# A change to a kernel

A Trainium2 kernel in raw Bass. Each change is traced through the code before it is run; then its result is given, and at the end why.

## The inputs

From the reference program:

~~~python
kernel_name = 'mk_flamingo_gated_d4_seqx_r8_3a62a4'
~~~

The reference program's inputs, by name, type and shape:

~~~text
x: float32 [16, 128, 256]
ctx_2048: float32 [16, 128, 256]
mask_Bx1xSxS_fk0: float32 [16, 1, 128, 128]
mask_BxS2_ik0: int32 [16, 128]
g_xattn: float32 [4]
g_ffn: float32 [4]
L0_xattn_Wq: float32 [128, 128]
L0_xattn_bq: float32 [128]
L0_xattn_Wk: float32 [32, 128]
L0_xattn_bk: float32 [32]
L0_xattn_Wv: float32 [32, 128]
L0_xattn_bv: float32 [32]
L0_xattn_Wo: float32 [128, 128]
L0_xattn_bo: float32 [128]
L0_ffn_gate_w: float32 [8, 256]
L0_ffn_expert_fc1: float32 [8, 176, 256]
L0_ffn_expert_fc2: float32 [8, 176, 256]
L0_ffn_expert_proj: float32 [8, 256, 176]
L0_ffn_shared_fc1: float32 [704, 256]
L0_ffn_shared_fc2: float32 [704, 256]
L0_ffn_shared_proj: float32 [256, 704]
L0_ffn_shared_gate_w: float32 [1, 256]
L1_xattn_Wq: float32 [256, 256]
L1_xattn_Wk: float32 [256, 256]
L1_xattn_Wv: float32 [256, 256]
L1_xattn_Wo: float32 [256, 256]
L1_xattn_gate: float32 [1, 32, 1, 1]
L1_ffn_gate_up_proj: float32 [4, 256, 512]
L1_ffn_down_proj: float32 [4, 256, 256]
L2_xattn_Wq: float32 [256, 256]
L2_xattn_bq: float32 [256]
L2_xattn_Wk: float32 [256, 256]
L2_xattn_bk: float32 [256]
L2_xattn_Wv: float32 [256, 256]
L2_xattn_bv: float32 [256]
L2_xattn_Wo: float32 [256, 256]
L2_xattn_bo: float32 [256]
L2_xattn_ln_gamma: float32 [256]
L2_xattn_ln_beta: float32 [256]
L2_xattn_residual_scale: float32 []
L2_ffn_w_gate: float32 [832, 256]
L2_ffn_w_up: float32 [832, 256]
L2_ffn_w_down: float32 [256, 832]
L3_xattn_Wq: float32 [256, 2048]
L3_xattn_Wk: float32 [256, 512]
L3_xattn_Wv: float32 [256, 512]
L3_xattn_Wo: float32 [2048, 256]
L3_xattn_q_norm_w: float32 [128]
L3_xattn_k_norm_w: float32 [128]
L3_ffn_gate_w: float32 [64, 256]
L3_ffn_gate_up_proj: float32 [64, 256, 192]
L3_ffn_down_proj: float32 [64, 96, 256]
L3_ffn_shared_gate_w: float32 [192, 256]
L3_ffn_shared_up_w: float32 [192, 256]
L3_ffn_shared_down_w: float32 [256, 192]
~~~

## The kernel

This version passes the check below. Parts that the changes do not touch are left out, as marked.

~~~python
from contextlib import ExitStack
import numpy as np
import concourse.bass as bass
from concourse import mybir
F32 = mybir.dt.float32
BF16 = mybir.dt.bfloat16
U32 = mybir.dt.uint32
I32 = mybir.dt.int32
ALU = mybir.AluOpType
ACT = mybir.ActivationFunctionType
AXX = mybir.AxisListType.X
P = 128
NB = 16
S = 128
D = 256
KD = D // P
BANK = 512
BLK = 4
NBLK = NB // BLK
# ... lines 20 to 50 left out
    def up(self, by=1):
        self.total += by
        return self.sem, by
    def now(self):
        return self.sem, self.total
    def at(self, n):
        return self.sem, self.base + n
class Arena:
    def __init__(self, tensor, lo, hi):
        self.tensor, self.at, self.hi = tensor, lo, hi
# ... lines 61 to 72 left out
class Machine:
    def __init__(self, nc, A, out):
# ... lines 75 to 80 left out
        self.X = [self.x_all[:, b * D:(b + 1) * D] for b in range(NB)]
# ... lines 82 to 86 left out
        self.stats = [keep.f32(16) for _ in range(6)]
    def mark(self, name):
        if name not in self.marks:
            self.marks[name] = Mark(self.nc, name)
        mark = self.marks[name]
        mark.base = mark.total
        return mark
# ... lines 94 to 97 left out
def setup(m):
# ... lines 99 to 107 left out
    sp.dma_start(m.X[0], A["x"][0]).then_inc(*m.x_first.up(16))
    sp.dma_start(m.x_all[:, D:BLK * D].rearrange("p (b d) -> p b d", b=BLK - 1), A["x"][1:BLK].rearrange("b s d -> s b d")).then_inc(*m.x_in[0].up(16))
# ... lines 110 to 120 left out
def load_x_block(m, i):
    lo = i * BLK
    m.nc.sync.dma_start(m.x_all[:, lo * D:(lo + BLK) * D].rearrange("p (b d) -> p b d", b=BLK),
                        m.A["x"][lo:lo + BLK].rearrange("b s d -> s b d")).then_inc(*m.x_in[i].up(16))
def ln_stats(m, src, n, var_ready, ring=None):
    ring = ring or m.stats
    dve, chain, s = m.nc.vector, m.chain, ring[n % len(ring)]
    dve.bn_stats(s[:, 0:6], src).then_inc(*chain.up())
    dve.wait_ge(*chain.now())
    dve.bn_aggr(s[:, 6:8], s[:, 0:6]).then_inc(*chain.up())
    dve.wait_ge(*chain.now())
    dve.tensor_scalar(s[:, 8:9], s[:, 7:8], 1.0, EPS_LN, ALU.mult, ALU.add).then_inc(*var_ready.up())
def ln_root(m, n, var_ready, rstd_ready, ring=None):
    ring = ring or m.stats
    pool, s = m.nc.gpsimd, ring[n % len(ring)]
    pool.wait_ge(*var_ready.at(n + 1))
    pool.tensor_tensor(s[:, 8:9], s[:, 8:9], m.half_neg, ALU.pow).then_inc(*rstd_ready.up())
def ln_apply(m, src, dst, n, rstd_ready, ring=None):
    ring = ring or m.stats
    dve, s = m.nc.vector, ring[n % len(ring)]
    dve.wait_ge(*rstd_ready.at(n + 1))
    return dve.tensor_scalar(dst, src, s[:, 6:7], s[:, 8:9], ALU.subtract, ALU.mult)
# ... lines 143 to 170 left out
def l0_attention(m):
# ... lines 172 to 179 left out
    xn_t = [early.f32(T0) for _ in range(3)]
# ... lines 181 to 210 left out
    var_ready, rstd_ready, xn_ready = m.mark("var_ready"), m.mark("rstd_ready"), m.mark("xn_ready")
# ... lines 212 to 218 left out
    top_split, top_turned, top_kept = m.mark("sums_ready"), m.mark("sums_turned"), m.mark("xt_kept")
    valued, av_kept, av_turned, av_read = m.mark("valued"), m.mark("av_scaled"), m.mark("av_summed"), m.mark("av_read")
    out_turned, out_kept, projected, proj_read = m.mark("xn_turned"), m.mark("normed"), m.mark("projected"), m.mark("proj_read")
# ... lines 222 to 244 left out
    def pe_queries(b):
        if b >= 3:
            pe.wait_ge(*ctx_kept.at(b + 1))
        pe.wait_ge(*xn_ready.at(b + 1))
        pe.matmul(q_bank(b)[:, 0:T0], wq, xn_t[b % 3], start=True, stop=True)
        pe.matmul(q_bank(b)[:, T0:2 * T0], wqp, xn_t[b % 3], start=True, stop=True).then_inc(*q_made.up())
# ... lines 251 to 409 left out
    def dve_norm_stats(b):
        dve.wait_ge(*(m.x_in[b // BLK].at(16) if b else m.x_first_in))
        ln_stats(m, m.X[b], b, var_ready)
    def dve_norm(b):
        if b >= 3:
            dve.wait_ge(*q_made.at(b - 2))
        ln_apply(m, m.X[b], xn_t[b % 3], b, rstd_ready).then_inc(*xn_ready.up())
# ... lines 417 to 448 left out
    def dve_split_top(b):
# ... lines 450 to 456 left out
        dve.tensor_tensor(top_rest, top, hi, ALU.subtract).then_inc(*chain.up())
# ... lines 458 to 460 left out
        dve.tensor_tensor(lo, top_rest, mid, ALU.subtract).then_inc(*top_split.up())
# ... lines 462 to 475 left out
    def dve_program():
# ... lines 477 to 480 left out
        for b in range(3):
            dve_norm_stats(b)
        for b in range(3):
            dve_norm(b)
# ... lines 485 to 503 left out
        for u in range(LAST):
# ... lines 505 to 517 left out
            if b + 3 < NB:
                if i == 0:
                    dve_norm_stats(b + 3)
                if i == 2:
                    dve_norm(b + 3)
# ... lines 523 to 533 left out
            if u == LAST - 11:
                ffn.dve_norm_stats(0)
            if u == LAST - 9:
                ffn.dve_norm(0)
# ... lines 538 to 649 left out
    def pool_queries_rest(b):
        q_a, q_b, _, _ = rope_room(b)
        pool.wait_ge(*q_hi.at(b + 1))
        pool.tensor_tensor(q_b, q_a, qpart[b % 2][:, 0], ALU.subtract).then_inc(*q_rest.up())
    def pool_queries_lo(b):
        pool.wait_ge(*q_mid.at(b + 1))
        pool.tensor_tensor(qpart[b % 2][:, 2], rope_room(b)[1], qpart[b % 2][:, 1], ALU.subtract).then_inc(*q_lo.up())
    def pool_keys_rest(b):
        _, _, k_a, k_b = rope_room(b)
        pool.wait_ge(*k_hi.at(b + 1))
        pool.tensor_tensor(k_b[0:32], k_a[0:32], kpart[b % 2][:, 0], ALU.subtract).then_inc(*k_rest.up())
    def pool_keys_lo(b):
        pool.wait_ge(*k_mid.at(b + 1))
        pool.tensor_tensor(kpart[b % 2][:, 2], rope_room(b)[3][0:32], kpart[b % 2][:, 1], ALU.subtract).then_inc(*k_lo.up())
    def pool_add(b):
        pool.wait_ge(*proj_read.at(b + 1))
        pool.tensor_tensor(m.X[b], m.X[b], y_t[b % 2], ALU.add).then_inc(*x_done.up())
    def pool_clear_stack(i):
        pool.memset(q_raw[i], 0.0).then_inc(*stacks_cleared.up())
    def pool_program():
        for i in range(3):
            pool_clear_stack(i)
        for b in range(3):
            ln_root(m, b, var_ready, rstd_ready)
# ... lines 674 to 678 left out
        for u in range(LAST):
# ... lines 680 to 682 left out
            if b + 3 < NB:
                if i == 0:
                    ln_root(m, b + 3, var_ready, rstd_ready)
# ... lines 686 to 770 left out
def l0_ffn(m, ahead, room, wide):
# ... lines 772 to 776 left out
    xn = ahead.f32(BLK * D)
    xt_t = [split_cols(ahead.f32(KD * BANK), KD) for _ in range(2)]
    small = [ahead.f32(400) for _ in range(2)]
    cs_t = [ahead.bf16(BLK * 96) for _ in range(2)]
# ... lines 781 to 785 left out
    var_ready, rstd_ready, xn_ready = m.mark("f_var"), m.mark("f_rstd"), m.mark("xq_ready")
    xn_turned, xt_kept = m.mark("xq_turned"), m.mark("xq_kept")
# ... lines 788 to 798 left out
    def cuts(blk):
        r, at, got = small[blk % 2], 0, {}
        for name, n in (("logit", 9), ("prob", 8), ("top", 8), ("comb", 9), ("eq", 8), ("index", 8), ("mx", 1), ("sum", 1), ("tmp", 9), ("idx", 8)):
            got[name] = r[:, at:at + BLK * n]
            if name == "idx":
                got[name] = got[name].bitcast(U32)
            got[name] = got[name].rearrange("p (b n) -> p b n", b=BLK)
            at += BLK * n
        return got
    def bc8(a):
        return a.broadcast_to([P, BLK, E0])
    def pe_turn_x(blk, k):
        pe.wait_ge(*xn_ready.at(BLK * (blk + 1)))
        if k:
            pe.wait_ge(*xt_kept.at(2 * blk + 1))
        elif blk:
            pe.wait_ge(*ct_ready.at(blk))
        for i in range(BLK):
            last = pe.transpose(pro_bank[:, i * P:(i + 1) * P], xn[:, i * D + k * P:i * D + (k + 1) * P], m.ident)
        last.then_inc(*xn_turned.up())
    def pe_router(blk):
        pe.wait_ge(*xt_kept.at(2 * blk + 2))
        for i in range(BLK):
# ... lines 822 to 824 left out
    def pe_turn_combine(blk):
        pe.wait_ge(*cs_ready.at(blk + 1))
        pb = pro_bank.bitcast(BF16)[0:96, 0:BANK]
        for i in range(BLK):
            last = pe.transpose(pb[:, i * P:(i + 1) * P], cs_t[blk % 2][:, 96 * i:96 * i + 96], m.ident_bf)
        last.then_inc(*cs_turned.up())
    def pe_up(v):
        blk, f = divmod(v, NF0)
        M, fs = rows[f], slice(f * P, f * P + rows[f])
        if f == 0:
            pe.wait_ge(*xt_kept.at(2 * blk + 2))
# ... lines 836 to 842 left out
        blk, f = divmod(v, NF0)
# ... lines 844 to 848 left out
    def pe_down(v):
        blk, f = divmod(v, NF0)
# ... lines 851 to 856 left out
        for i in range(BLK):
# ... lines 858 to 879 left out
    def dve_norm_stats(blk):
        dve.wait_ge(*m.x_l0a.at(BLK * (blk + 1)))
        for i in range(BLK):
            ln_stats(m, m.X[blk * BLK + i], blk * BLK + i, var_ready)
    def dve_norm(blk):
        if blk:
            dve.wait_ge(*xn_turned.at(2 * blk))
        for i in range(BLK):
            n = blk * BLK + i
            ln_apply(m, m.X[n], xn[:, i * D:(i + 1) * D], n, rstd_ready).then_inc(*xn_ready.up())
    def dve_router_logits(blk):
        c, chain = cuts(blk), m.chain
        dve.wait_ge(*gate_made.at(blk + 1))
        dve.tensor_copy(c["logit"], pro_bank[:, 0:16 * BLK].rearrange("p (b n) -> p b n", b=BLK)[:, :, 0:9]).then_inc(*logits_read.up())
# ... lines 894 to 896 left out
        dve.tensor_tensor(c["prob"], c["logit"][:, :, 0:8], bc8(c["mx"]), ALU.subtract).then_inc(*gate_read.up())
    def dve_router_top(blk):
# ... lines 899 to 906 left out
        for i in range(BLK):
            dve.max(c["top"][:, i], c["prob"][:, i]).then_inc(*chain.up())
        dve.wait_ge(*chain.now())
        for i in range(BLK):
# ... lines 911 to 913 left out
    def dve_router_combine(blk):
# ... lines 915 to 917 left out
        iob = iota8.unsqueeze(1).broadcast_to([P, BLK, E0])
# ... lines 919 to 928 left out
    def dve_router_split(blk):
        c, chain = cuts(blk), m.chain
        c4 = cs_t[blk % 2].rearrange("p (b i w) -> p b i w", b=BLK, i=3)
# ... lines 932 to 936 left out
        dve.tensor_tensor(c["tmp"], c["comb"], c4[:, :, 0, 0:9], ALU.subtract).then_inc(*chain.up())
# ... lines 938 to 940 left out
        dve.tensor_tensor(c4[:, :, 2, 0:9], c["tmp"], c4[:, :, 1, 0:9], ALU.subtract).then_inc(*cs_ready.up())
# ... lines 942 to 948 left out
        M, h, th, up = rows[f], h_t[v % 3], th_t[v % 3], up_bank[v % 2]
# ... lines 950 to 958 left out
    def dve_add(blk):
        xs = m.x_all[:, blk * BLK * D:(blk + 1) * BLK * D]
# ... lines 961 to 969 left out
    def dve_program():
        for v in range(2, NV + 1):
# ... lines 972 to 976 left out
            if blk + 1 < NBLK:
                if f == 2:
                    dve_norm_stats(blk + 1)
                if f == 3:
                    dve_norm(blk + 1)
# ... lines 982 to 991 left out
    def act_keep_x(blk, k):
        act.wait_ge(*xn_turned.at(2 * blk + k + 1))
        if blk >= 2:
            act.wait_ge(*upped.at(NF0 * (blk - 1)))
        act.activation(xt_t[blk % 2][:, k], pro_bank, ACT.Copy).then_inc(*xt_kept.up())
# ... lines 997 to 1016 left out
    def pool_roots(blk):
        for n in range(blk * BLK, blk * BLK + BLK):
            ln_root(m, n, var_ready, rstd_ready)
    def pool_program():
        for blk in range(1, NBLK):
# ... lines 1022 to 1038 left out
    stage.dve_clear, stage.dve_norm_stats, stage.dve_norm, stage.dve_select_weights = dve_clear, dve_norm_stats, dve_norm, dve_select_weights
# ... lines 1040 to 1065 left out
def l1_attention(m):
# ... lines 1067 to 1103 left out
    var_ready, rstd_ready, xn_ready = m.mark("var_ready"), m.mark("rstd_ready"), m.mark("xn_ready")
    xn_turned, xt_kept = m.mark("xn_turned"), m.mark("xt_kept")
# ... lines 1106 to 1146 left out
    def pe_turn_x(pair):
        pe_take_pro(xt_kept, pair + 1)
        pe.wait_ge(*xn_ready.at(PAIR * (pair + 1)))
# ... lines 1150 to 1152 left out
        last.then_inc(*xn_turned.up())
    def pe_queries(pair):
        pe_take_pro(q_read, pair + 1)
        pe.wait_ge(*xt_kept.at(pair + 1))
# ... lines 1157 to 1233 left out
        for at, work in ((-26, pe_adapter_keys), (-24, pe_turn_x), (-22, pe_queries), (-16, pe_keys)):
# ... lines 1235 to 1237 left out
        for at, i, work in ((-4, 0, pe_turn_top), (-2, 0, pe_values), (4, 1, pe_turn_top), (7, 1, pe_values), (18, 0, pe_project_out), (29, 1, pe_project_out)):
# ... lines 1239 to 1276 left out
    def dve_norm_stats(pair):
        for i in range(PAIR):
            n = PAIR * pair + i
            ln_stats(m, m.X[n], n, var_ready)
    def dve_norm(pair):
        if pair:
            dve.wait_ge(*xn_turned.at(pair))
        for i in range(PAIR):
            n = PAIR * pair + i
            ln_apply(m, m.X[n], xn[:, i * D:(i + 1) * D], n, rstd_ready).then_inc(*xn_ready.up())
    def dve_rope(pair, made, cos, sin, bank_read, roped, parts_before):
# ... lines 1288 to 1297 left out
        dve.tensor_tensor(v2[0], v2[0], m2[0], ALU.subtract).then_inc(*roped.up())
# ... lines 1299 to 1326 left out
    def dve_split_top(b):
# ... lines 1328 to 1334 left out
        dve.tensor_tensor(top_rest, top, hi, ALU.subtract).then_inc(*chain.up())
# ... lines 1336 to 1338 left out
        dve.tensor_tensor(lo, top_rest, mid, ALU.subtract).then_inc(*top_split.up())
# ... lines 1340 to 1356 left out
    def dve_add(b):
        dve.wait_ge(*projected.at(b + 1))
        dve.scalar_tensor_tensor(m.X[b], pro_bank[:, 0:D], m.gates[:, 1:2], m.X[b], ALU.mult, ALU.add).then_inc(*x_done.up())
    def dve_pro_slot(g):
        for at, work in ((-28, dve_norm_stats), (-26, dve_norm), (-21, dve_rope_queries), (-15, dve_rope_keys)):
            pair = in_pair(g, at)
            if pair and not (pair == 1 and work is dve_norm_stats):
                work(pair)
        for at, i, work in ((-6, 0, dve_mask), (2, 1, dve_mask), (19, 0, dve_add), (30, 1, dve_add)):
# ... lines 1366 to 1368 left out
    def dve_program():
        dve.wait_ge(*m.x_l0f.at(NBLK))
        dve_norm_stats(0)
        dve_norm(0)
        dve_norm_stats(1)
# ... lines 1374 to 1405 left out
    def act_keep_x(pair):
        act.wait_ge(*xn_turned.at(pair + 1))
        if pair >= 2:
            act.wait_ge(*v_made.at(2 * pair - 2))
        act.activation(xt_t[pair % 2], split_cols(pro_bank, KD), ACT.Copy).then_inc(*xt_kept.up())
# ... lines 1411 to 1442 left out
        for at, work in ((-25, act_keep_adapter), (-23, act_keep_x)):
# ... lines 1444 to 1446 left out
        for i, at in enumerate((-24, -20, -14)):
# ... lines 1448 to 1453 left out
        for at, i, work in ((-3, 0, act_keep_top), (-1, 0, act_values), (5, 1, act_keep_top), (8, 1, act_values)):
# ... lines 1455 to 1476 left out
    def pool_rest(n):
        pool.wait_ge(*p_hi.at(n + 1))
        pool.tensor_tensor(tmp, val, split_cols(part_t[n % 2], 3)[:, 0], ALU.subtract).then_inc(*p_rest.up())
    def pool_lo(n):
        pool.wait_ge(*p_mid.at(n + 1))
        pool.tensor_tensor(split_cols(part_t[n % 2], 3)[:, 2], tmp, split_cols(part_t[n % 2], 3)[:, 1], ALU.subtract).then_inc(*p_lo.up())
# ... lines 1483 to 1493 left out
    def pool_roots(pair):
        for i in range(PAIR):
            ln_root(m, PAIR * pair + i, var_ready, rstd_ready)
# ... lines 1497 to 1500 left out
        for i, at in enumerate((-24, -20, -14)):
# ... lines 1502 to 1524 left out
        sp.dma_start(mask_t[b % 2], A["mask1"][b]).then_inc(*mask_in[b % 2].up(16))
    def sp_store_parts(pair, kind):
        n = 3 * pair + KINDS.index(kind)
        p5 = part_t[n % 2].rearrange("p (i c b n) -> p i c b n", i=3, c=KD, b=PAIR)
        sp.wait_ge(*p_lo.at(n + 1))
        for t in range(PAIR):
            for c in range(KD):
                dst = parts_dram[kind][pair * PAIR + t, :, c * P:(c + 1) * P, :].rearrange("i r t -> r i t")
                sp.dma_start(dst, p5[:, :, c, t, :]).then_inc(*parts_out[n % 2].up(16))
    def sp_load_stack(b, kind):
        n = 3 * (b // PAIR) + KINDS.index(kind)
        ring = 2 if kind == "k" else 3
        if b >= ring and kind == "k":
            sp.wait_ge(*scored.at(4 * (b - 2) + 4))
        elif b >= ring:
            sp.wait_ge(*turned.at(16 * (b - 3) + 16))
        else:
            sp.wait_ge(*stack_cleared.at(CLEARED[kind, b]))
        sp.wait_ge(*parts_out[n % 2].at(64 * (n // 2 + 1)))
        for part, cnt, at in TERMS:
            dst = stack_raw[kind][b % ring].bitcast(BF16)[HD1 * at:HD1 * (at + cnt)]
            if kind == "q":
                src = parts_dram[kind][b, part].rearrange("(d h) t -> d (h t)", d=HD1).unsqueeze(0).broadcast_to([cnt, HD1, H1 * S])
            else:
                src = parts_dram[kind][b, 0:cnt].rearrange("i (d h) t -> i d (h t)", d=HD1)
            sp.dma_start(dst, src).then_inc(*stack_in[kind][b % ring].up(16))
    def sp_send_top(b):
        sp.wait_ge(*top_kept.at(b + 1))
        for i in range(3):
            sp.dma_start(stack_raw["q"][b % 3].bitcast(BF16)[ONES_AT + i:ONES_AT + i + 1, :], top_row[b % 2][32 * i:32 * i + 32, :]).then_inc(*top_in[b % 3].up(16))
    def sp_program():
        sp.wait_ge(*m.x_l0f.at(NBLK))
        sp_mask(0)
        sp_mask(1)
        sp_store_parts(0, "a")
        sp_store_parts(0, "q")
        for kind in "aq":
            sp_load_stack(0, kind)
        sp_store_parts(0, "k")
        for p in range(-1, NPAIR):
            if p >= 0 and 2 * p + 2 < NB:
                sp_mask(2 * p + 2)
            if 2 * p + 2 < NB:
                sp_load_stack(2 * p + 2, "k")
            if p >= 0:
                sp_send_top(2 * p + 1)
            if 2 * p + 3 < NB:
                sp_load_stack(2 * p + 3, "a")
                sp_load_stack(2 * p + 3, "q")
            if p + 2 < NPAIR:
                sp_store_parts(p + 2, "a")
            if 2 * p + 3 < NB:
                if p >= 0:
                    sp_mask(2 * p + 3)
                sp_load_stack(2 * p + 3, "k")
            if p + 2 < NPAIR:
                sp_store_parts(p + 2, "q")
            if 2 * p + 2 < NB:
                sp_send_top(2 * p + 2)
            if 2 * p + 4 < NB:
                sp_load_stack(2 * p + 4, "a")
                sp_load_stack(2 * p + 4, "q")
            if p + 2 < NPAIR:
                sp_store_parts(p + 2, "k")
    sp_program()
    dve_program()
    pe_program()
    act_program()
    pool_program()
def l1_ffn(m):
    nc, A = m.nc, m.A
    pe, dve, act, pool, sp = nc.tensor, nc.vector, nc.scalar, nc.gpsimd, nc.sync
    w = m.l1_weights
    HALF = NB * S // E1 // 2
    HB = NB // 2
    NUP = 2 * E1 * KD
    mem = Arena(m.sbuf, WORK_AT, COLS)
    xn_t = [mem.f32(BLK * D) for _ in range(2)]
    xT = mem.f32(KD * NB * S).rearrange("p (k e n) -> p k e n", k=KD, e=E1)
    yT = split_cols(mem.f32(KD * NB * S), KD)
    th_t = [mem.f32(HALF) for _ in range(3)]
    h_t = [split_cols(mem.f32(KD * HALF), KD) for _ in range(2)]
    var_ready, rstd_ready, xn_ready = m.mark("var_ready"), m.mark("rstd_ready"), m.mark("xn_ready")
    xn_turned, xt_kept = m.mark("xn_turned"), m.mark("xt_kept")
    upped, tanhed, silued, gated = m.mark("scored"), m.mark("exped"), m.mark("maxed"), m.mark("normed")
    downed, y_kept, y_turned = m.mark("projected"), m.mark("ctx_kept"), m.mark("ctx_turned")
    x_done = m.x_l1f = m.mark("x_after_l1_ffn")
    up_bank = [m.bank(i) for i in range(4)]
    down_bank = [m.bank(4), m.bank(5)]
    turn_bank = m.bank(6, 2)
    y_bank = [turn_bank, turn_bank, m.bank(0, 2), m.bank(2, 2)]
    def job(g):
        half, h = divmod(g, E1 * KD)
        return (half, *divmod(h, KD))
    def pe_turn_x(blk):
        pe.wait_ge(*xn_ready.at(BLK * (blk + 1)))
        if blk:
            pe.wait_ge(*xt_kept.at(blk))
        for i in range(BLK):
            for k in range(KD):
                last = pe.transpose(turn_bank[:, (k * BLK + i) * P:(k * BLK + i + 1) * P], xn_t[blk % 2][:, i * D + k * P:i * D + (k + 1) * P], m.ident)
        last.then_inc(*xn_turned.up())
    def pe_up(g):
        half, e, c = job(g)
        if g == 0 or g == NUP // 2:
            pe.wait_ge(*xt_kept.at(2 * half + 2))
        if g >= 4:
            pe.wait_ge(*gated.at(g - 3))
        for n in range(2):
            for k in range(KD):
                last = pe.matmul(up_bank[g % 4][:, n * HALF:(n + 1) * HALF], w.gu[:, e, k, n * D + c * P:n * D + (c + 1) * P], xT[:, k, e, half * HALF:(half + 1) * HALF],
                                 start=(k == 0), stop=(k == KD - 1))
        last.then_inc(*upped.up())
    def pe_down(d):
        e = d % E1
        pe.wait_ge(*gated.at(2 * d + 2))
        if d >= 2:
            pe.wait_ge(*y_kept.at(d - 1))
        for c in range(KD):
            for k in range(KD):
                last = pe.matmul(down_bank[d % 2][:, c * HALF:(c + 1) * HALF], w.down[:, e, k, c * P:(c + 1) * P], h_t[d % 2][:, k], start=(k == 0), stop=(k == KD - 1))
        last.then_inc(*downed.up())
    def pe_turn_y(blk):
        pe.wait_ge(*y_kept.at(E1 * (blk // 2 + 1)))
        if blk == 1:
            pe.wait_ge(*x_done.at(1))
        for i in range(BLK):
            for k in range(KD):
                last = pe.transpose(y_bank[blk][:, (i * KD + k) * P:(i * KD + k + 1) * P], yT[:, k, (blk * BLK + i) * P:(blk * BLK + i + 1) * P], m.ident)
        last.then_inc(*y_turned.up())
    def pe_program():
        pe_turn_x(0)
        pe_turn_x(1)
        for g in range(NUP + 2):
            if g < NUP:
                pe_up(g)
            if g >= 3 and g % 2:
                pe_down((g - 3) // 2)
            if g == 5:
                pe_turn_x(2)
            if g == 7:
                pe_turn_x(3)
            if g == 12:
                pe_turn_y(0)
            if g == 14:
# ... lines 1670 to 1685 stand in the diff
        th, up = th_t[g % 3], up_bank[g % 4]
        dve.wait_ge(*tanhed.at(g + 1))
        dve.scalar_tensor_tensor(th, th, 1.0, up[:, 0:HALF], ALU.add, ALU.mult).then_inc(*silued.up())
        dve.wait_ge(*silued.at(g + 1))
        if d >= 2:
            dve.wait_ge(*downed.at(d - 1))
        dve.scalar_tensor_tensor(h_t[d % 2][:, c], th, 0.5, up[:, HALF:2 * HALF], ALU.mult, ALU.mult).then_inc(*gated.up())
    def dve_add(blk):
        xs = m.x_all[:, blk * BLK * D:(blk + 1) * BLK * D]
        dve.wait_ge(*y_turned.at(blk + 1))
# ... lines 1696 to 1710 stand in the diff
                dve_add(1)
        for blk in range(2, NBLK):
            dve_add(blk)
    def act_keep_x(blk):
        act.wait_ge(*xn_turned.at(blk + 1))
        dst = xT[:, :, :, blk * P:(blk + 1) * P].rearrange("p k e n -> p k n e")
        act.activation(dst, turn_bank.rearrange("p (k n e) -> p k n e", k=KD, e=E1), ACT.Copy).then_inc(*xt_kept.up())
    def act_tanh(g):
        act.wait_ge(*upped.at(g + 1))
        if g >= 3:
            act.wait_ge(*gated.at(g - 2))
        act.activation(th_t[g % 3], up_bank[g % 4][:, 0:HALF], ACT.Tanh, scale=0.5).then_inc(*tanhed.up())
    def act_keep_y(d):
        half, e = divmod(d, E1)
        act.wait_ge(*downed.at(d + 1))
        dst = yT[:, :, half * NB * S // 2:(half + 1) * NB * S // 2].rearrange("p k (n e) -> p k n e", e=E1)[:, :, :, e]
        act.activation(dst, split_cols(down_bank[d % 2], KD), ACT.Copy).then_inc(*y_kept.up())
    def act_program():
        act_keep_x(0)
        act_keep_x(1)
        for g in range(NUP + 2):
            if g < NUP:
                act_tanh(g)
            if g >= 3 and g % 2:
                act_keep_y((g - 3) // 2)
            if g == 5:
# ... lines 1737 to 1746 stand in the diff
    sp_program()
    dve_program()
    pe_program()
    act_program()
    pool_program()
class L2Weights:
    def __init__(self, m):
        self.m, mem = m, Arena(m.sbuf, A_AT, B_AT)
        self.wq, self.wk, self.wv = (split_cols(mem.f32(KD * D), KD) for _ in range(3))
        self.wo = split_cols(mem.f32(KD * D), KD)
        self.bq, self.bk, self.bv = mem.f32(KD), mem.f32(KD), mem.f32(KD)
        self.bo, self.gamma, self.beta = (mem.f32(D) for _ in range(3))
        self.rs = mem.f32(1)
        self.att, self.attb = mem.f32(NB), mem.f32(NB)
        self.mask = mem.f32(NB).bitcast(I32)
        self.raw_at = mem.at
        self.raw = [split_cols(mem.f32(KD * F2), KD) for _ in range(2)] + [split_cols(mem.f32(NF2 * D), NF2)]
        self.raw_end = mem.at
        self.q = [split_cols(mem.bf16(KD * F2), KD) for _ in range(2)] + [split_cols(mem.bf16(NF2 * D), NF2)]
        self.loaded = m.mark("l2_weights_loaded")
    def load(self):
        A, sp, loaded = self.m.A, self.m.nc.sync, self.loaded
        for dst, name in ((self.wq, "l2_wqT"), (self.wk, "l2_wkT"), (self.wv, "l2_wvT"), (self.raw[0], "l2_wgT"), (self.raw[1], "l2_wuT")):
            sp.dma_start(dst, chunks_of(A[name])).then_inc(*loaded.up(16))
        full = F2 // P
        sp.dma_start(self.raw[2][:, 0:full], chunks_of(A["l2_wdT"][0:full * P], full)).then_inc(*loaded.up(16))
        sp.dma_start(self.raw[2][0:F2 - full * P, full], A["l2_wdT"][full * P:]).then_inc(*loaded.up(16))
        sp.dma_start(self.wo, chunks_of(A["l2_wo_rows"])).then_inc(*loaded.up(16))
        for dst, name in ((self.bq, "l2_bq"), (self.bk, "l2_bk"), (self.bv, "l2_bv")):
            sp.dma_start(dst, A[name]).then_inc(*loaded.up(16))
        for n, dst in enumerate((self.bo, self.gamma, self.beta)):
            sp.dma_start(dst, A["l2_rows"][n:n + 1].broadcast_to([P, D])).then_inc(*loaded.up(16))
        sp.dma_start(self.rs, A["l2_rs"].broadcast_to([P, 1])).then_inc(*loaded.up(16))
        sp.dma_start(self.mask, A["mask2T"]).then_inc(*loaded.up(16))
class L3Weights:
    PIECES = 5
    def __init__(self, m):
        self.m, mem = m, Arena(m.sbuf, B_AT, WORK_AT)
        self.wq = split_cols(mem.f32(KD * H3 * HD3), KD)
        self.wk, self.wv = (split_cols(mem.f32(KD * G3 * HD3), KD) for _ in range(2))
        self.wo = split_cols(mem.f32(H3 * D), H3)
        self.w = mem.f32(4)
        self.loaded = m.mark("l3_weights_loaded")
    def load_piece(self, i):
        A, sp, loaded = self.m.A, self.m.nc.sync, self.loaded
        if i < 2:
            sp.dma_start(self.wq[:, i], chunks_of(A["l3_wq"])[:, i]).then_inc(*loaded.up(16))
        elif i == 2:
            sp.dma_start(self.wk, chunks_of(A["l3_wk"])).then_inc(*loaded.up(16))
            sp.dma_start(self.wv, chunks_of(A["l3_wv"])).then_inc(*loaded.up(16))
            sp.dma_start(self.w[:, 0:2], A["l3_qkw"]).then_inc(*loaded.up(16))
        else:
            lo = 8 * (i - 3)
            sp.dma_start(self.wo[:, lo:lo + 8], chunks_of(A["l3_wo"], H3)[:, lo:lo + 8]).then_inc(*loaded.up(16))
def layer_2(m):
    nc, A = m.nc, m.A
    pe, dve, act, pool, sp = nc.tensor, nc.vector, nc.scalar, nc.gpsimd, nc.sync
    w = m.l2_weights
    N = N2
    mem, raw = Arena(m.sbuf, WORK_AT, COLS), Arena(m.sbuf, w.raw_at, w.raw_end)
    xn = mem.f32(PAIR * D)
    xt_t = [split_cols(mem.f32(KD * N), KD) for _ in range(2)]
    val_t = [mem.f32(2 * KD * N) for _ in range(2)]
    part_t = [mem.bf16(3 * KD * N) for _ in range(2)]
    d_t = [mem.f32(8 * P) for _ in range(4)]
    turn_t = [mem.f32(D + P + 8) for _ in range(2)]
    stack = {n: [mem.bf16(H2 * S) for _ in range(2)] for n in "kq"}
    v_t = [mem.f32(H2 * 32) for _ in range(3)]
    attn_t = [mem.f32(2 * P) for _ in range(2)]
    y_t = [mem.f32(D + 16) for _ in range(2)]
    ones, minus_round, row = mem.f32(P), mem.f32(1), mem.f32(D, 1)
    wsum, wscale = mem.f32(16), mem.f32(16)
    n_t = [mem.f32(D) for _ in range(2)]
    xq_t = [split_cols(mem.bf16(D), KD) for _ in range(2)]
    s_t = [mem.f32(16) for _ in range(3)]
    th_t, h_t = ([raw.f32(F2) for _ in range(2)] for _ in range(2))
    ht_t = [raw.bf16(NF2 * P) for _ in range(2)]
    parts_dram = {n: m.dram(f"l2_{n}_parts", [NB, 3, D, S], BF16) for n in "kq"}
    pro_stats, ffn_stats = m.stats[0:4], m.stats[4:6]
    parts_out = [m.mark(f"tile_stored_{i}") for i in range(2)]
    stack_in = {n: [m.mark(f"rows_loaded_{2 * k + i}") for i in range(2)] for k, n in enumerate("kq")}
    cleared, set_ready, scaled, row_made, row_kept = m.mark("cleared_by_dve"), m.mark("l2_set"), m.mark("wo_cleared"), m.mark("k_ready"), m.mark("k_roped")
    var_ready, rstd_ready, xn_ready = m.mark("var_ready"), m.mark("rstd_ready"), m.mark("xn_ready")
    xn_turned, xt_kept, beta_added = m.mark("xn_turned"), m.mark("xt_kept"), m.mark("y_affine")
# ... lines 1831 to 1862 left out
    def pe_turn_x(pair):
        pe.wait_ge(*k_read.at(pair + 1))
        pe.wait_ge(*xn_ready.at(PAIR * (pair + 1)))
# ... lines 1866 to 1868 left out
        last.then_inc(*xn_turned.up())
    def pe_queries(pair):
        pe.wait_ge(*xt_kept.at(pair + 1))
# ... lines 1872 to 1877 left out
    def pe_values(b):
        if b == 0:
            pe.wait_ge(*xt_kept.at(2))
# ... lines 1881 to 1884 left out
        else:
            pe.wait_ge(*xt_kept.at((b + 1) // 2 + 1))
# ... lines 1887 to 2003 left out
    def dve_set():
# ... lines 2005 to 2007 left out
        dve.tensor_scalar(w.attb, w.att, 1.0, 50.0, ALU.subtract, ALU.mult).then_inc(*set_ready.up())
# ... lines 2009 to 2036 left out
    def dve_ternary(n, part, rows):
# ... lines 2038 to 2041 left out
        dve.tensor_scalar(src, src, ROUND, -1.0, ALU.subtract, ALU.max).then_inc(*chain.up())
        dve.wait_ge(*chain.now())
        dve.tensor_scalar(dst, src, 1.0, None, ALU.min).then_inc(*weights_ready.up())
    def dve_norm_stats(pair):
        for i in range(PAIR):
            n = PAIR * pair + i
            ln_stats(m, m.X[n], n, var_ready, pro_stats)
# ... lines 2049 to 2075 left out
    def dve_add_attention(b):
        d, s = y_t[b % 2][:, 0:D], y_t[b % 2][:, D:D + 16]
        dve.scalar_tensor_tensor(d, av_bank[:, 0:D], s[:, 6:7], w.gamma, ALU.subtract, ALU.mult).then_inc(*y_read.up())
# ... lines 2079 to 2081 left out
        dve.scalar_tensor_tensor(m.X[b], d, s[:, 8:9], m.X[b], ALU.mult, ALU.add).then_inc(*x_mid.up())
    def dve_ffn_stats(f):
        dve.wait_ge(*x_mid.at(f + 1))
        ln_stats(m, m.X[f], f, f_var, ffn_stats)
# ... lines 2086 to 2121 left out
    def dve_ffn_add(f):
        dve.wait_ge(*out_scale.at(f + 1))
        dve.wait_ge(*downed.at(f + 1))
        dve.scalar_tensor_tensor(m.X[f], down_bank[:, 0:D], s_t[f % 3][:, 10:11], m.X[f], ALU.mult, ALU.add).then_inc(*x_done.up())
    def dve_program():
        dve.wait_ge(*m.x_l1f.at(NBLK))
        dve_norm_stats(0)
        dve_norm_stats(1)
# ... lines 2130 to 2133 left out
        for i in range(NB + 3):
# ... lines 2135 to 2142 left out
            if i % 2 == 0 and i // 2 + 2 < NPAIR:
                dve_norm_stats(i // 2 + 2)
# ... lines 2145 to 2184 left out
    def act_keep_x(pair):
        act.wait_ge(*xn_turned.at(pair + 1))
        if pair >= 2:
            act.wait_ge(*q_made.at(pair - 1))
        act.activation(xt_t[pair % 2], split_cols(pro_bank, KD), ACT.Copy).then_inc(*xt_kept.up())
# ... lines 2190 to 2208 left out
    def act_less_mean(f):
# ... lines 2210 to 2212 left out
        act.activation(n_t[f % 2], m.X[f], ACT.Identity, bias=ffn_stats[f % 2][:, 6:7], scale=-1.0).then_inc(*f_less.up())
# ... lines 2214 to 2270 left out
    def pool_norm(pair):
        if pair:
            pool.wait_ge(*xn_turned.at(pair))
        for i in range(PAIR):
            n = PAIR * pair + i
            s = pro_stats[n % len(pro_stats)]
            pool.wait_ge(*rstd_ready.at(n + 1))
            pool.tensor_scalar(xn[:, i * D:(i + 1) * D], m.X[n], s[:, 6:7], s[:, 8:9], ALU.subtract, ALU.mult).then_inc(*xn_ready.up())
    def pool_add_beta(b):
        pool.wait_ge(*xn_ready.at(b + 1))
        pool.tensor_tensor(m.X[b], m.X[b], w.beta, ALU.add).then_inc(*beta_added.up())
    def pool_rest(j):
        val, tmp = val_t[j % 2][:, 0:KD * N], val_t[j % 2][:, KD * N:]
        pool.wait_ge(*p_hi.at(j + 1))
        pool.tensor_tensor(tmp, val, split_cols(part_t[j % 2], 3)[:, 0], ALU.subtract).then_inc(*p_rest.up())
    def pool_lo(j):
        pool.wait_ge(*p_mid.at(j + 1))
        pool.tensor_tensor(split_cols(part_t[j % 2], 3)[:, 2], val_t[j % 2][:, KD * N:], split_cols(part_t[j % 2], 3)[:, 1], ALU.subtract).then_inc(*p_lo.up())
# ... lines 2289 to 2303 left out
    def pool_program():
        pool.wait_ge(*m.x_l1f.at(NBLK))
        for n in range(4):
            ln_root(m, n, var_ready, rstd_ready, pro_stats)
        pool_norm(0)
        pool_rest(0)
        pool_norm(1)
# ... lines 2311 to 2318 left out
        for i in range(NB + 3):
# ... lines 2320 to 2331 left out
            if i % 2 == 0 and pair < NPAIR:
                for n in range(PAIR * pair, PAIR * pair + PAIR):
                    ln_root(m, n, var_ready, rstd_ready, pro_stats)
                pool_norm(pair)
# ... lines 2336 to 2388 left out
def l3_attention(m):
# ... lines 2390 to 2410 left out
    before_f, before, ones, zeros = mem.f32(P), mem.bf16(P), mem.bf16(P), mem.f32(DX)
# ... lines 2412 to 2418 left out
    pro_stats, route_stats = m.stats[0:4], m.stats[4:6]
    router_in, set_ready = m.mark("l3_router_loaded"), m.mark("l2_set")
    var_ready, rstd_ready, xn_ready = m.mark("var_ready"), m.mark("rstd_ready"), m.mark("xn_ready")
    xn_turned, xt_kept = m.mark("xn_turned"), m.mark("xt_kept")
# ... lines 2423 to 2437 left out
        r, at, got = small[b % 2], 0, {}
# ... lines 2439 to 2449 left out
    def pe_turn_x(pair):
        pe.wait_ge(*xn_ready.at(PAIR * (pair + 1)))
        pe_take_misc(xt_kept, pair + 1)
# ... lines 2453 to 2455 left out
        last.then_inc(*xn_turned.up())
    def pe_queries(pair, g):
        n = G3 * pair + g
        if g == 0:
            pe.wait_ge(*xt_kept.at(pair + 1))
# ... lines 2461 to 2610 left out
    def dve_norm_stats(pair):
        for i in range(PAIR):
            n = PAIR * pair + i
            ln_stats(m, m.X[n], n, var_ready, pro_stats)
    def dve_norm(pair):
        if pair:
            dve.wait_ge(*xn_turned.at(pair))
        for i in range(PAIR):
            n = PAIR * pair + i
            ln_apply(m, m.X[n], xn[:, i * D:(i + 1) * D], n, rstd_ready, pro_stats).then_inc(*xn_ready.up())
# ... lines 2621 to 2675 left out
    def dve_add(b):
        dve.wait_ge(*projected.at(b + 1))
        dve.scalar_tensor_tensor(m.X[b], out_bank[:, 0:D], m.gates[:, 3:4], m.X[b], ALU.mult, ALU.add).then_inc(*x_done.up())
    def dve_route_stats(b):
        dve.wait_ge(*x_done.at(b + 1))
        ln_stats(m, m.X[b], b, r_var, route_stats)
    def dve_route_norm(b):
        if b >= 2:
            dve.wait_ge(*route.scattered[b % 2].at(96 * (b // 2)))
        ln_apply(m, m.X[b], xr_t[b % 2][:, 0:D], b, r_rstd, route_stats).then_inc(*xr_ready.up())
# ... lines 2686 to 2726 left out
    def dve_program():
        dve.wait_ge(*m.x_l2.at(NB))
        dve_norm_stats(0)
        dve_norm_stats(1)
        dve_norm(0)
# ... lines 2732 to 2735 left out
        dve_norm(1)
# ... lines 2737 to 2741 left out
        for u in range(NU + 13):
# ... lines 2743 to 2759 left out
            if r == 1 and b % 2 == 0 and b // 2 + 2 < NPAIR:
                dve_norm_stats(b // 2 + 2)
            if u < NU:
                dve_normalise(u)
            if r == 2 and b % 2 == 0 and b // 2 + 2 < NPAIR:
                dve_norm(b // 2 + 2)
# ... lines 2766 to 2775 left out
    def act_keep_x(pair):
        act.wait_ge(*xn_turned.at(pair + 1))
        if pair >= 2:
            act.wait_ge(*q_made.at(G3 * (pair - 1)))
        act.activation(xt_t[pair % 2], split_cols(misc, KD), ACT.Copy).then_inc(*xt_kept.up())
# ... lines 2781 to 2875 left out
    def pool_program():
        pool.wait_ge(*m.x_l2.at(NB))
        for n in range(4):
            ln_root(m, n, var_ready, rstd_ready, pro_stats)
# ... lines 2880 to 2882 left out
        for u in range(NU + 13):
# ... lines 2884 to 2888 left out
            if r == 1 and b % 2 == 0 and b // 2 + 2 < NPAIR:
                for i in range(PAIR):
                    ln_root(m, PAIR * (b // 2 + 2) + i, var_ready, rstd_ready, pro_stats)
# ... lines 2892 to 2915 left out
def l3_experts(m):
# ... lines 2917 to 2945 left out
    turned, x_kept, upped, tanhed, silued, gated = (m.mark(n) for n in ("diff_turned", "xt_kept", "scored", "exped", "maxed", "normed"))
    h_turned, h_kept, downed, y_kept = (m.mark(n) for n in ("xn_turned", "e_kept", "valued", "av_read"))
    s_norm, s_turned, s_kept, s_upped, s_tanhed, s_silued = (m.mark(n) for n in ("xn_ready", "k_roped", "k_bank_read", "k_projected", "k_squared", "k_var"))
# ... lines 2949 to 3040 left out
        th, h, up = he_t[n % 2][:, 0:I3], he_t[n % 2][:, I3:2 * I3], up_bank[n % 2]
# ... lines 3042 to 3050 left out
    def dve_shared_norm(b):
# ... lines 3052 to 3054 left out
        dve.tensor_scalar(sx_t[b % 2], m.X[b], s[:, 0:1], s[:, 1:2], ALU.subtract, ALU.mult).then_inc(*s_norm.up())
    def dve_shared_gate(b):
        h, up = sh_t[b % 2], up_bank[b % 2]
# ... lines 3058 to 3061 left out
    def dve_shared_add(b):
        dve.wait_ge(*s_downed.at(b + 1))
        dve.scalar_tensor_tensor(m.X[b], down_bank[b % 2][:, 0:D], m.gates[:, 7:8], m.X[b], ALU.mult, ALU.add).then_inc(*x_shared.up())
# ... lines 3065 to 3076 left out
    def dve_combine(b):
# ... lines 3078 to 3085 left out
        dve.scalar_tensor_tensor(m.X[b], g3[:, 0], m.gates[:, 7:8], m.X[b], ALU.mult, ALU.add).then_inc(*x_done.up())
    def dve_combine_rest(b):
# ... lines 3088 to 3092 left out
        dve.scalar_tensor_tensor(m.X[b], g3[:, 3], m.gates[:, 7:8], m.X[b], ALU.mult, ALU.add).then_inc(*chain.up())
# ... lines 3094 to 3187 left out
    def sp_program():
# ... lines 3189 to 3212 left out
        for b in range(FIRST + 2):
            if b < FIRST:
                sp.wait_ge(*x_done.at(b + 1))
                sp.dma_start(m.out[b], m.X[b]).then_inc(*stored.up(16))
            if b >= 2:
                sp.wait_ge(*x_shared.at(FIRST + b - 1))
                sp.dma_start(m.out[FIRST + b - 2], m.X[FIRST + b - 2]).then_inc(*stored.up(16))
# ... lines 3220 to 3332 left out
~~~

## The check

Each version is built for the chip and then run in the instruction-level simulator with its race detector on. The run must end, and the outputs must be finite and agree with the reference within bounds. A version can fail by a data race, a semaphore race, a deadlock, NaN or inf, wrong values, a read of memory that it has not written, or a refusal by the build. The simulator fills memory that was never written with NaN and refuses most reads of bytes that still belong to an earlier tile.

## Change 1, to the kernel above

~~~diff
--- before.py
+++ after.py
@@ -1670,16 +1670,13 @@
                 pe_turn_y(1)
         pe_turn_y(2)
         pe_turn_y(3)
-    def dve_norm(n):
-        blk, i = divmod(n, BLK)
+    def dve_norm_stats(n):
+        if n >= HB + len(m.stats):
+            dve.wait_ge(*xn_ready.at(n - len(m.stats) + 1))
         ln_stats(m, m.X[n], n, var_ready)
-        if n >= 1:
-            dve_norm_apply(n - 1)
     def dve_norm_apply(n):
         blk, i = divmod(n, BLK)
-        if blk >= 2 and i == 0:
-            dve.wait_ge(*xn_turned.at(blk - 1))
-        ln_apply(m, m.X[n], xn_t[blk % 2][:, i * D:(i + 1) * D], n, rstd_ready).then_inc(*xn_ready.up())
+        ln_apply(m, m.X[n], xn_t[blk][:, i * D:(i + 1) * D], n, rstd_ready).then_inc(*xn_ready.up())
     def dve_gate(g):
         half, e, c = job(g)
         d = g // 2
@@ -1696,15 +1693,18 @@
         dve.scalar_tensor_tensor(xs, y_bank[blk], m.gates[:, 5:6], xs, ALU.mult, ALU.add).then_inc(*x_done.up())
     def dve_program():
         dve.wait_ge(*m.x_l1a.at(NB))
-        for n in range(HB):
-            dve_norm(n)
+        dve_norm_stats(0)
+        for n in range(1, HB):
+            dve_norm_stats(n)
+            dve_norm_apply(n - 1)
+        dve_norm_stats(HB)
         dve_norm_apply(HB - 1)
+        for n in range(HB + 1, HB + BLK):
+            dve_norm_stats(n)
         for g in range(NUP):
-            if g < HB:
-                ln_stats(m, m.X[HB + g], HB + g, var_ready)
+            if g < BLK:
+                dve_norm_stats(HB + BLK + g)
             dve_gate(g)
-            if g < HB:
-                dve_norm_apply(HB + g)
             if g == 13:
                 dve_add(0)
             if g == 15:
@@ -1737,10 +1737,19 @@
                 act_keep_x(2)
             if g == 7:
                 act_keep_x(3)
+    def pool_norm(n):
+        blk, i = divmod(n, BLK)
+        st = m.stats[n % len(m.stats)]
+        if i == 0:
+            pool.wait_ge(*xn_turned.at(blk - 1))
+        pool.wait_ge(*rstd_ready.at(n + 1))
+        pool.tensor_scalar(xn_t[blk % 2][:, i * D:(i + 1) * D], m.X[n], st[:, 6:7], st[:, 8:9], ALU.subtract, ALU.mult).then_inc(*xn_ready.up())
     def pool_program():
         pool.wait_ge(*m.x_l1a.at(NB))
         for n in range(NB):
             ln_root(m, n, var_ready, rstd_ready)
+            if n >= HB:
+                pool_norm(n)
     def sp_program():
         sp.wait_ge(*m.x_l1a.at(NB))
         m.l2_weights.load()
~~~

### Trace

1. The diff, hunk by hunk.
- `dve_norm(n)` becomes `dve_norm_stats(n)`. It writes `m.stats[n % 6]` and, for n >= HB + 6 = 14, first waits on `xn_ready`.
- `dve_norm_apply` loses its `xn_turned` wait and indexes `xn_t[blk]` instead of `xn_t[blk % 2]`.
- `dve_program` runs stats 0 to 11 and applies 0 to 7 up front, then stats 12 to 15 in gates g = 0 to 3. The applies for 8 to 15 leave VectorE.
- The new `pool_norm(n)` reads `m.X[n]` and the stats slot, writes `xn_t[blk % 2]`, and increments `xn_ready`.
- `pool_program` calls `pool_norm(n)` after `ln_root` for n = 8 to 15.

2. Are the new operands legal? `xn_t` comes from the SBUF arena `mem`, and X and stats are also SBUF. The same shape, `pool.tensor_scalar(xn[...], m.X[n], s[:, 6:7], s[:, 8:9], ALU.subtract, ALU.mult)`, already stands in layer 2. No PSUM operand reaches GpSimd. `xn_t` has two entries, and the remaining VectorE applies have blk 0 or 1, so `xn_t[blk]` stays in range.

3. Does a stats slot get overwritten while still needed? `m.stats` has 6 entries.
- n = 8 takes slot 2, last used by n = 2, whose apply is earlier on VectorE.
- n = 9, 10 and 11 take slots 3, 4 and 5, used by 3, 4 and 5.
- n = 12 and 13 take slots 0 and 1, used by 6 and 7, also applied earlier on VectorE. Each of those applies waited for `rstd_ready`, so Pool's write of column 8 is ordered too.
- n = 14 takes slot 2, used by 8, which Pool reads. The wait is `xn_ready.at(14 - 6 + 1)` = 9. n = 15 waits for 10.

Those two counts need checking against who increments.

4. The counts of `xn_ready`. VectorE makes eight increments (n = 0 to 7) and Pool makes eight (n = 8 to 15). The readers are `pe_turn_x(blk)` at 4, 8, 12 and 16, and VectorE at 9 and 10. The count of 8 names a particular tile only if Pool's first increment comes after VectorE's eighth. Question: is that so?

5. The VectorE order around the hand-over:
- n = 7 in the loop: `dve_norm_stats(7)`, `dve_norm_apply(6)`.
- Next `dve_norm_stats(HB)`, that is stats 8, ending in `.then_inc(*var_ready.up())`, which brings `var_ready` to 9.
- Only then `dve_norm_apply(HB - 1)`, apply 7, which waits for `rstd_ready.at(8)` and increments `xn_ready`.

6. The Pool order: `ln_root(8)` waits `var_ready.at(9)`, satisfied by stats 8. Then `pool_norm(8)` has blk = 2 and i = 0. It waits `xn_turned.at(1)`, then `rstd_ready.at(9)`, which is Pool's own root. `xn_turned` reaches 1 from `pe_turn_x(0)`, which needs only `xn_ready.at(4)`, applies 0 to 3. No wait here depends on apply 7.

So after stats 8, apply 7 on VectorE and `pool_norm(8)` on Pool are unordered. Both increment `xn_ready`.

7. What can meet `pe_turn_x(1)`? It waits `xn_ready.at(BLK * 2)` = 8. After apply 6 the count is 7. The eighth can be apply 7, or it can be `pool_norm(8)`. In the second case PE transposes `xn_t[1]` columns 3 * D to 4 * D before apply 7 has written them. The Trainium skill's overview says the engines run in parallel and synchronise only through semaphores, so VectorE's shorter path to apply 7 is a likelihood, not an order. A wait that two different increments can meet is present in the printed lines.

8. Is the removed VectorE order a possible rescue? Formerly every `xn_ready` increment came from one in-order queue, so the count was exact. The moved increments lose that. `xn_turned.at(1)` replaces only the guard on `xn_t[0]`, and does not involve tile 7.

9. The remaining waits on `xn_ready`. Root 9 needs `var_ready` 10, from stats 9, which follows apply 7 on VectorE. So `pool_norm(9)` and later ones come after apply 7. A count of 9 needs apply 7 and `pool_norm(8)`, since VectorE's other applies give 7 and Pool's second increment lies behind apply 7. VectorE's waits for 9 and 10, and PE's waits for 12 and 16, are therefore exact. `pe_turn_x(0)` at 4 is exact as well: Pool's first increment is behind stats 8 and so behind applies 0 to 6. Only the wait for 8 is ambiguous.

10. Overwriting `xn_t`. `pool_norm(8)` to 11 write `xn_t[0]` after `xn_turned.at(1)`. `pool_norm(12)` waits `xn_turned.at(2)` before `xn_t[1]`, and the rest follow it on Pool's queue. Each Pool tile also takes its mean and root through `rstd_ready.at(n + 1)`, which covers the GpSimd result read by the next Pool instruction.

11. Deadlock? Stats 14 in gate g = 2 waits for `pool_norm(8)`, which needs stats 8 and `pe_turn_x(0)`, both early. `pe_turn_x(2)` at PE g = 5 needs tiles to 11, whose stats precede the gates. `pe_turn_x(3)` at g = 7 needs stats 15, issued before VectorE's gate 3. Pool's tile 12 needs `pe_turn_x(1)`, before any `pe_up`. No cycle forms.

12. X tiles 8 to 15 are overwritten by `dve_add(2)` and `dve_add(3)` only after `y_turned`, which lies behind the transposes of those same tiles. This does not conflict with Pool's reads.

13. Forecast. One fault was found: `xn_ready` changes its incrementing engine between 8 and 9 without an order between apply 7 and `pool_norm(8)`. The wait for 8 in `pe_turn_x(1)` can be met by either. Usual timing would put apply 7 first, so values would probably stay right. The detector is expected to object to the semaphore itself, with an unordered read of `xn_t[1]` as the data-side view of the same fault.

Verdict before the run: it fails with a semaphore race (chance of passing: 15 in 100).

### Result

The version failed with a semaphore race.

~~~text
SemaphoreRace: Pool (I-15028) increments semaphore 159:xn_ready from 40 to 41 and is not ordered after PE (I-14748)'s wait for it >= 40, which can be met by DVE (I-14616) (incremented it to 40) and also by this update: on hardware the wait may pass after either.
~~~

## Trying a fix

Step 7 found this fault. With a base of 32, the message's 40 is `pe_turn_x(1)`'s wait for 8; DVE's update is apply 7, and Pool's 40 to 41 is `pool_norm(8)`. Pool needs a wait for eight before that update.

~~~diff
--- before.py
+++ after.py
@@ -1741,4 +1741,6 @@
         blk, i = divmod(n, BLK)
         st = m.stats[n % len(m.stats)]
+        if n == HB:
+            pool.wait_ge(*xn_ready.at(HB))
         if i == 0:
             pool.wait_ge(*xn_turned.at(blk - 1))
~~~

Pool's first `xn_ready` update now follows all eight VectorE updates that PE's wait counts. Only VectorE can satisfy the new wait, because Pool has not incremented yet. Apply 7 needs root 7, which Pool issues earlier, so no cycle forms. Counts and memory stay the same. The remaining risk is a second hazard in the handed-over statistics slots, guarded by waits for 9 and 10, or in a left-out line. Chance of passing: 92 in 100.

The patched version passed the check.

The patched version passed in the simulator and was not run on a chip. The pass confirms that the new wait removes the race and forms no deadlock there. The patch cures the fault: Pool's first `xn_ready` increment now follows all eight from VectorE. It gives up only the chance for `pool_norm(8)` to run before apply 7. Another way to mend, issuing `dve_norm_apply(HB - 1)` before `dve_norm_stats(HB)`, was not tried.

## Why change 1 failed

The message reports an increment that is not ordered after PE's wait. An increment that a wait did not count, but that could also meet it, is safe only if ordered after the wait or after the increments that the wait counted. `pool_norm(8)` was ordered after neither.

Before the change, VectorE made every `xn_ready` increment in this layer, so in-order issue let a count name its tiles. A chip could be harmed too: the Trainium skill's overview says engines synchronise only through semaphores, though likely timing favours VectorE.

The trace in hindsight. The forecast was right. Step 6 decided it, and step 7 named the wait that the message reports. The recounts of step 9 hold: a count of 9 does need apply 7, since seven applies and `pool_norm(8)` make only 8 and Pool's second increment lies behind apply 7. The result settles the doubt of step 13: the detector objected to the semaphore, and VectorE did come first in that run. The pass of the patched version supports steps 3, 10 and 11 as far as the simulator goes.

To carry over. When part of a stream of increments moves to a second engine, check for every wait on that semaphore whether each increment that it does not count is ordered after the increments that it counts, or after the wait itself.
